# A change to a kernel

A Trainium2 kernel in raw Bass. Each change is traced through the code before it is run; then its result is given, and at the end why.

## The inputs

The reference program's inputs, by name, type and shape:

~~~text
x: float32 [2, 512, 1024]
ctx_4096: float32 [2, 1024, 1024]
L0_attn_attn_qkvw: float32 [1024, 3072]
L0_attn_attn_qkvb: float32 [3072]
L0_attn_attn_ow: float32 [1024, 1024]
L0_attn_attn_ob: float32 [1024]
L0_xattn_x1_scale: float32 [1]
L0_xattn_x1_zp: float32 [1]
L0_xattn_x2_scale: float32 [1]
L0_xattn_x2_zp: float32 [1]
L0_ffn_W_base: float32 [1024, 1024]
L0_ffn_b_base: float32 [1024]
L0_ffn_W_router: float32 [8, 1024]
L0_ffn_A: float32 [8, 16, 1024]
L0_ffn_B: float32 [8, 1024, 16]
~~~

## The kernel

This version passes the check below. Parts that the changes do not touch are left out, as marked.

~~~python
import concourse.bass as bass
from concourse import mybir
from concourse.alu_op_type import AluOpType as ALU
from contextlib import ExitStack
def decoder_layer(nc, xT, x, wqkv, qkvb, ow, ob, ctx_in, scales, wbT, bb, art, bt, out):
    f32, f32r, bf16, u32 = mybir.dt.float32, mybir.dt.float32r, mybir.dt.bfloat16, mybir.dt.uint32
    ACT = mybir.ActivationFunctionType
    AX = mybir.AxisListType.X
    P = 128
    H = x.shape[1]
    TOK = x.shape[0]
    NB = ctx_in.shape[0]
    S = TOK // NB
    KT = H // P
    HD = 32
    HPG = P // HD
    G = H // P
    QT = S // P
    NS = HPG * QT
    UNITS = G * NB
# ... lines 21 to 28 left out
    PACK_HI2, PACK_LO, SHIFT = HD, 2 * HD, 3 * HD
    NT = TOK // P
    PACK_INC = 6 * 16
    FIRST = KT - 1
    es = ExitStack()
    with es:
        KB = 1024
        base = 16512
        def at(name, off, shape, dt):
            return nc.alloc_sbuf_tensor_at(name, shape, dt, offset=base + int(off * KB))
        big_hi = at("big_hi", 0, [P, KT, H], f32r)
        big_lo = at("big_lo", 32, [P, KT, H], f32r)
        big_raw = at("big_raw", 32, [P, KT, H], f32)
# ... lines 42 to 48 left out
        qp = at("qp", 108, [P, 2, HPG, S], f32r)
# ... lines 50 to 60 left out
        m_row = at("m_row", 190.75, [NS, 2, P], f32r)
        bias = at("bias", 191.875, [P, G, 3], f32)
        c_raw = at("c_raw", 192, [P, H], f32)
        ob_sb = at("ob_sb", 200, [P, H], f32)
        c_q = at("c_q", 204, [P, H], bf16)
        m_col = at("m_col", 206, [P, NS], f32)
        sc = at("sc", 206.0625, [P, 12], f32)
        consts = at("consts", 206.125, [P, 4], f32)
# ... lines 69 to 88 stand in the diff
        c1_sum = at("c1_sum", 191.75, [P, 2], f32)
        x2T = at("x2T", 64, [P, KT, P], f32)
        x2T_hi = [at(f"x2T_hi{q}", 68 + 4 * q, [P, KT, P], f32r) for q in range(2)]
        x2T_lo = [at(f"x2T_lo{q}", off, [P, KT, P], f32r) for q, off in enumerate((76, 104))]
        art_sb = at("art_sb", 108, [P, KT, ER + NE], f32)
        bt_hi = at("bt_hi", 112.25, [P, H], f32r)
        bt_lo = at("bt_lo", 116.25, [P, H], f32r)
# ... lines 96 to 99 left out
        bt_raw = at("bt_raw", 100, [P, H], f32)
        xb = at("xb", 180, [P, 2, H], f32)
        x2s = at("x2s", 192, [P, 2, H], f32)
        bb_sb = at("bb_sb", 200, [P, H], f32)
        banks = [es.enter_context(nc.psum_tensor(f"bank{i}", [P, 512], f32)) for i in range(8)]
        PROJ0, PROJ1, ST0, CTX = 0, 1, 4, 6
        MAX = (2, 3, 7)
        def rows_bank(s):
# ... lines 108 to 123 stand in the diff
        max_mm rowmax m_mm m_hi_ok m_ok shift_in st_mm exp_ok sum_ok pv_mm r_ok r_mm r_row_ok r_out r_in ctx_ok
        ctx_out const_ok idb_ok ctxq_in ctxq_1 ctxq_2 ctxq_ok c2_out ow_hi ow_lo wb_in const_w
        cs_mm corr_ok sc_ok
        cx_pool cx_hi_ok cx_lo_ok cx_split cx7_hi cx7_lo xr_ok a_half a_mm r1_half r1_ok st1 mv1 ve1 rstd1 nm1 x1_ok qp1 qp2 c1_ok tr_mm c1T_ok
# ... lines 128 to 131 left out
        sem = {n: es.enter_context(nc.semaphore(n)) for n in names}
        big_in = [[es.enter_context(nc.semaphore(f"big_in{b}_{k}")) for k in range(KT)] for b in range(NB)]
        c2_in = [es.enter_context(nc.semaphore(f"c2_in{b}")) for b in range(NB)]
        wv_in = es.enter_context(nc.semaphore("wv_in"))
        by_parity = {n: [es.enter_context(nc.semaphore(f"{n}_{q}")) for q in range(2)]
# ... lines 137 to 152 left out
            return s < UNITS, 1 <= s <= UNITS, s >= 2
        def divides(s):
# ... lines 155 to 160 stand in the diff
        def bank(i, lo=0, hi=512):
            return banks[i][:, lo:hi]
        @block.sync
        def _(sp):
            def load_x(b, k):
                sp.dma_start(big_raw[:, k, b * S:(b + 1) * S], xT[k * P:(k + 1) * P, b * S:(b + 1) * S]).then_inc(big_in[b][k], 16)
            wq_v = wqkv.rearrange("g p a k c -> g p (a k c)")
            for k in range(KT):
                sp.dma_start(w_raw[:, 0:2, k], wqkv[0, :, 0:2, k]).then_inc(big_in[0][k], 16)
# ... lines 170 to 177 left out
            def pack(s, par, j, which):
                rows = slice(j * HD, (j + 1) * HD)
                if which == "q":
                    parts = ((qp, 0, q_hi), (qp, PACK_HI2, q_lo), (qp, PACK_LO, q_hi))
                else:
                    parts = ((kp, 0, k_hi), (kp, PACK_HI2, k_hi), (kp, PACK_LO, k_lo))
                if not isinstance(s, int) or s >= 2:
                    sp.wait_ge(sem["st_mm"], NS * (s - 2) + QT * (j + 1))
                for dst, row, src in parts:
# ... lines 187 to 197 stand in the diff
            def store_recip(u):
                wait_alone(sp, sem["r_row_ok"], u + 1)
                if not isinstance(u, int) or u >= 1:
                    wait_alone(sp, sem["r_in"], 16 * HPG * u)
                sp.dma_start(r_d, r_row[:, :]).then_inc(sem["r_out"], 16)
            def spread_recip(u):
                wait_alone(sp, sem["r_out"], 16 * (u + 1))
                if not isinstance(u, int) or u >= 1:
                    wait_alone(sp, sem["ctx_ok"], u)
                for j in range(HPG):
                    sp.dma_start(r_all[j * HD:(j + 1) * HD, :], r_heads[j:j + 1, :].to_broadcast([HD, S])).then_inc(sem["r_in"], 16)
# ... lines 209 to 213 left out
            def step(s, par, g):
                proj, maxima, finish = stages(s)
# ... lines 216 to 220 left out
                def load_w():
                    if begin:
                        sp.wait_ge(sem["wq_lo"], KT)
                    wait_alone(sp, sem["w_split"], 3 * (g + 1) - 1 + FIRST)
# ... lines 225 to 232 stand in the diff
                    store_recip(s - 2)
                if proj:
                    wait_alone(sp, sem["lo_ok"], 2 * s + 1)
# ... lines 236 to 241 stand in the diff
                    if begin:
# ... lines 243 to 247 left out
                    if 2 not in early:
# ... lines 249 to 254 stand in the diff
                        pack(s, par, 3, "q")
# ... lines 256 to 261 left out
                if isinstance(s, int) and s == 1:
                    sp.dma_start(ob_sb[:, :], ob.rearrange("(a n) -> a n", a=1).to_broadcast([P, H])).then_inc(sem["const_w"], 16)
# ... lines 264 to 267 left out
            with sp.Fori(2, G - 1) as g:
                step(2 * g, 0, g)
# ... lines 270 to 282 stand in the diff
                    sp.wait_ge(sem["r1_ok"], n - 1)
                sp.dma_start(xres[:, q, :], x[n * P:(n + 1) * P, :]).then_inc(by_parity["xr_in"][q], 16)
            def store_x2(n):
                sp.wait_ge(sem["x2_ok"], n + 1)
                sp.dma_start(x2_d[n * P:(n + 1) * P, :], qtmp[:, n % 2, :]).then_inc(by_parity["x2_out"][n % 2], 16)
            def load_x2(n, par):
# ... lines 289 to 291 left out
                if isinstance(n, int):
                    sp.wait_ge(by_parity["x2_out"][par], 16 * (n // 2 + 1))
                sp.dma_start(x2s[:, par, :], x2_d[bass.ds(n * P, P), :]).then_inc(by_parity["x2_in"][par], 16)
# ... lines 295 to 317 stand in the diff
            load_residual(3)
            sp.wait_ge(sem["ctx_out"], 16 * (UNITS - 1))
            load_tile(4)
            sp.wait_ge(sem["a_mm"], 2)
            load_c2(1)
            load_tile(5)
            load_residual(4)
            for k in range(KT):
                sp.dma_start(wb_raw[:, k], wbT[k * P:(k + 1) * P, 0:S]).then_inc(sem["wb_in"], 16)
# ... lines 327 to 335 left out
            load_residual(7)
            store_x2(3)
            sp.wait_ge(sem["xr_ok"], NT)
            sp.dma_start(bb_sb[:, :], bb.rearrange("(a n) -> a n", a=1).to_broadcast([P, H])).then_inc(sem["bt_in"], 16)
            store_x2(4)
            sp.wait_ge(sem["cx_split"], NT // 2)
# ... lines 342 to 349 stand in the diff
            load_x2(3, 1)
# ... lines 351 to 353 left out
            for q in range(2):
                sp.wait_ge(by_parity["x2_out"][q], 16 * NT // 2)
            with sp.Fori(2, NT // 2) as i:
# ... lines 357 to 361 left out
            for half, done in ((1, "o_second"), (0, "o_first")):
                cols = slice(half * 512, (half + 1) * 512)
                sp.wait_ge(sem[done], 1)
                sp.dma_start(out[(NB * S - P):NB * S, cols], r3[:, 1, cols]).then_inc(by_parity["o_out"][1], 16)
            for q in range(2):
                sp.wait_ge(by_parity["o_out"][q], 16 * NT // 2 + 16 * q)
        @block.tensor
        def _(pe):
            def split_mm(dst, lhs, rhs, k, last_k, first=None):
                for n, (a, b) in enumerate(((0, 0), (0, 1), (1, 0))):
# ... lines 372 to 377 stand in the diff
                        pe.wait_ge(sem["cx_lo_ok"], n + 1)
                    else:
                        pe.wait_ge(sem["cx_split"], n + 1 - NT // 2)
                    if n == 1:
                        pe.wait_ge(sem["v_ok"], UNITS)
                    elif n == 2:
                        pe.wait_ge(sem["ctx_ok"], UNITS - 1)
                    elif n == 3:
                        pe.wait_ge(sem["r1_ok"], 1)
                    elif n >= 4:
                        pe.wait_ge(sem["r1_ok"], n - 2 if n == 4 else n - 1)
# ... lines 389 to 395 stand in the diff
                if n == 0:
                    pe.wait_ge(sem["ow_lo"], h * KT + k + 1)
                if k == KT - 1 and n < NT // 2:
                    pe.wait_ge(sem["cx7_lo"], n + 1)
                home = n if n < 2 else 2 + n % 2
                mm = split_mm(bank(out_banks[n][h]), (cx_hi[home][:, k, :], cx_lo[home][:, k, :]),
# ... lines 402 to 404 left out
            def step(s, par, g):
                proj, maxima, finish = stages(s)
# ... lines 407 to 427 left out
                            pe.wait_ge(sem["w_split"], k + 1)
                        elif k == 0:
                            pe.wait_ge(sem["w_split"], FIRST + 2)
                    elif k == 0:
                        pe.wait_ge(sem["w_split"], 3 * g + piece + FIRST)
# ... lines 433 to 447 left out
                def score(n):
# ... lines 449 to 459 stand in the diff
                    if proj:
# ... lines 461 to 463 left out
                    nc.tensor.transpose(banks[rows_bank(s)][0:NS, 0:P], m_col[:, :], ident[:, :]).then_inc(sem["m_mm"], 1)
# ... lines 465 to 471 left out
                def score_t(n):
                    j, t = n // QT, n % QT
                    if n == 0:
                        pe.wait_ge(sem["shift_in"], 32 * (s - 1))
                        if isinstance(s, int) and s == 2:
                            pe.wait_ge(sem["plus_ok"], 1)
                            pe.wait_ge(sem["vT_ok"], 2)
                    if n >= 2:
                        pe.wait_ge(sem["exp_ok"], NS * (s - 2) + n - 1)
                    nc.tensor.matmul(bank(ST0 + n % 2), kp[0:SHIFT + 2, par, j, t * P:(t + 1) * P],
                                     qp[0:SHIFT + 2, par, j, :], start=True, stop=True).then_inc(sem["st_mm"], 1)
                def context():
# ... lines 484 to 490 stand in the diff
                        pe.wait_ge(sem["exp_ok"], NS * (s - 1) - QT + t + 1)
                        for j in range(HPG):
                            mm = nc.tensor.matmul(banks[context_bank(s - 2)][j * HD:(j + 1) * HD, :], v_nat[:, par, t, j * HD:(j + 1) * HD],
# ... lines 494 to 521 stand in the diff
                early = isinstance(s, int) and 1 <= s <= 2
# ... lines 523 to 530 left out
                if first:
                    for k in range(KT):
                        project(k)
                        project(KT + k)
# ... lines 535 to 541 stand in the diff
                    if proj and q % 2 == 0:
                        project(q // 2)
                    if maxima and done < NS and q == score_slot(done, second):
                        score(done)
# ... lines 546 to 553 stand in the diff
                    context()
# ... lines 555 to 694 left out
        def _(act):
# ... lines 696 to 704 left out
            nc.scalar.activation(w_hi[:, 2].rearrange("p k c -> p (k c)"), w_raw[:, 2].rearrange("p k c -> p (k c)"), ACT.Identity).then_inc(sem["wv_hi"], 1)
            def step(s, par, g):
                proj, maxima, finish = stages(s)
                prev = not isinstance(s, int) or s >= 1
                def exp_scores(i):
                    j, t = i // QT, i % QT
                    act.wait_ge(sem["st_mm"], NS * (s - 2) + i + 1)
                    if i == 0 and (not isinstance(s, int) or s >= 3):
                        act.wait_ge(sem["pv_mm"], s - 2)
# ... lines 714 to 725 stand in the diff
                    if isinstance(s, int) and s == 0 and q in (16, 33):
# ... lines 727 to 735 left out
                if proj:
# ... lines 737 to 741 left out
                    nc.scalar.activation(vT[:, :], bank(ST0 if isinstance(s, int) and s <= 1 else PROJ1), ACT.Identity,
                                         bias=bias[:, bass.ds(g, 1), 2:3].rearrange("p a b -> p (a b)")).then_inc(sem["vT_ok"], 1)
# ... lines 744 to 747 left out
            with act.Fori(2, G - 1) as g:
                step(2 * g, 0, g)
                step(2 * g + 1, 1, g)
            step(UNITS - 2, 0, G - 1)
            step(UNITS - 1, 1, G - 1)
            step(UNITS, 0, G)
            step(UNITS + 1, 1, G)
            def split_cx(n):
# ... lines 756 to 768 stand in the diff
                if n == 0:
                    act.wait_ge(sem["ctx_out"], 16 * (UNITS - 1))
# ... lines 771 to 774 left out
                nc.scalar.activation(c1[:, :], quant[:, :], ACT.Identity, bias=consts[:, 3:4], accum_out=c1_sum[:, n % 2:n % 2 + 1]).then_inc(sem["c1_ok"], 1)
# ... lines 776 to 780 left out
            def scale_product(m):
# ... lines 782 to 785 left out
                for h in range(2):
                    last = nc.scalar.activation(qtmp[:, m % 2, h * 512:(h + 1) * 512], bank(product_banks[h]), ACT.Identity,
                                                scale=sc[:, 5:6], bias=kcol[:, 1:2])
                last.then_inc(sem["t_ok"], 1)
            def normalise_x2(m):
                act.wait_ge(sem["nm2"], m + 1)
                nc.scalar.activation(qtmp[:, m % 2, :], x1s[m % 4][:, :], ACT.Identity, scale=mv[:, 1 + m % 2, 2:3], bias=mv[:, 1 + m % 2, 3:4]).then_inc(sem["x2_ok"], 1)
            def round_wb(h, k):
                cols = slice(h * 512, (h + 1) * 512)
                if h == 0:
                    act.wait_ge(sem["wb_in"], 16 * KT)
# ... lines 797 to 803 stand in the diff
                act.wait_ge(sem["xt_mm"], n + 1)
# ... lines 805 to 807 left out
                for h in range(2):
                    mm = nc.scalar.activation(x2T[:, 4 * h:4 * h + 4, :].rearrange("p k c -> p (k c)"), bank(into[h]), ACT.Copy)
                mm.then_inc(sem["xt_ok"], 1)
            def exp_logits(n):
                act.wait_ge(sem["rv3"], n + 1)
                nc.scalar.activation(rt[:, 8:16], rt[:, 0:8], ACT.Exp, bias=rt[:, 16:17]).then_inc(sem["re_ok"], 1)
# ... lines 814 to 887 left out
        def _(pool):
# ... lines 889 to 896 left out
                nc.gpsimd.tensor_tensor(w_lo[:, piece], w_raw[:, piece], w_hi[:, piece].bitcast(f32), ALU.subtract).then_inc(sem["w_split"], 1)
# ... lines 898 to 901 left out
                nc.gpsimd.tensor_tensor(w_lo[:, 1, k], w_raw[:, 1, k], w_hi[:, 1, k].bitcast(f32), ALU.subtract).then_inc(sem["w_split"], 1)
# ... lines 903 to 914 left out
            nc.gpsimd.tensor_tensor(w_lo[:, 2], w_raw[:, 2], w_hi[:, 2].bitcast(f32), ALU.subtract).then_inc(sem["w_split"], 1)
            pool.wait_ge(sem["w_split"], FIRST + 2)
            nc.gpsimd.memset(kp[SHIFT:SHIFT + 2, :, :, :].bitcast(f32), 1.0).then_inc(sem["plus_ok"], 1)
            pool.wait_ge(sem["plus_ok"], 1)
            def step(s, par, g):
                proj, maxima, finish = stages(s)
# ... lines 921 to 924 left out
                if proj:
                    wait_alone(pool, sem["ctxq_in"], 16 * (s + 1))
                    if isinstance(s, int) and s == 0:
                        pool.wait_ge(sem["sc_ok"], 3)
                    nc.gpsimd.tensor_scalar(c_raw[:, :], c_raw[:, :], sc[:, 6:7], sc[:, 3:4], ALU.mult, ALU.add).then_inc(sem["ctxq_1"], 1)
                if split:
                    if not second:
                        split_w(g + 1, 0, 3 * s + 1)
                    split_w(g + 1, 1, 3 * s + 2)
# ... lines 934 to 940 stand in the diff
            def split_tile(n):
                home, q, ks = n if n < 2 else 2 + n % 2, n % 2, slice(0, KT - 1)
                pool.wait_ge(by_parity["a_in"][q], 16 * (n // 2 + 1))
                if n == 0:
                    pool.wait_ge(sem["ctxq_ok"], UNITS)
                elif n == 1:
                    pool.wait_ge(sem["proj_done"], 3 * UNITS)
                elif n == 2:
# ... lines 949 to 957 stand in the diff
            split_tile(0)
            split_tile(1)
# ... lines 960 to 966 stand in the diff
                pool.wait_ge(by_parity["xr_in"][n % 2], 16 * (n // 2 + 1))
                nc.gpsimd.tensor_tensor(xres[:, n % 2, :], xres[:, n % 2, :], ob_sb[:, :], ALU.add).then_inc(sem["xr_ok"], 1)
            def rstd(ve, ok, n, row):
                pool.wait_ge(sem[ve], n)
                nc.gpsimd.tensor_tensor(mv[:, row, 2:3], mv[:, row, 1:2], consts[:, 0:1], ALU.pow).then_inc(sem[ok], 1)
            def add_correction(m):
                pool.wait_ge(sem["corr_ok"], m // (NT // 2) + 1)
                pool.wait_ge(sem["qp1"], m + 1)
                nc.gpsimd.tensor_tensor(x1s[m % 4][:, :], x1s[m % 4][:, :], corr[:, m // (NT // 2), :], ALU.add).then_inc(sem["x1c_ok"], 1)
            def split_wb(h, k):
                cols = slice(h * 512, (h + 1) * 512)
                pool.wait_ge(sem["wb_hi"], h * KT + k + 1)
                raw = big_raw[:, k, cols] if h else wb_raw[:, k, :]
                nc.gpsimd.tensor_tensor(big_lo[:, k, cols], raw, big_hi[:, k, cols].bitcast(f32), ALU.subtract).then_inc(sem["wb_lo_odd"], 1)
            def add_bias(n, par, i):
                pool.wait_ge(by_parity["x2_in"][par], 16 * (i + 1))
                if not isinstance(n, int) or n >= 2:
                    pool.wait_ge(sem["r3_ok"], n - 1)
                elif n == 1:
# ... lines 986 to 997 stand in the diff
            add_correction(0)
            rstd1(2)
# ... lines 1000 to 1002 left out
            rstd1(3)
# ... lines 1004 to 1040 left out
        def _(dve):
# ... lines 1042 to 1062 left out
                nc.vector.tensor_scalar(sc[:, 8:9], sc[:, 3:4], 0.0, QMAX, ALU.max, ALU.min).then_inc(sem["sc_ok"], 1)
                dve.wait_ge(sem["sc_ok"], 1)
                nc.vector.tensor_scalar(sc[:, 7:9], sc[:, 7:9], MAGIC, -MAGIC, ALU.add, ALU.add).then_inc(sem["sc_ok"], 1)
                dve.wait_ge(sem["sc_ok"], 2)
                nc.vector.tensor_tensor(sc[:, 9:10], sc[:, 7:8], sc[:, 1:2], ALU.subtract)
                nc.vector.tensor_tensor(sc[:, 10:11], sc[:, 8:9], sc[:, 3:4], ALU.subtract).then_inc(sem["sc_ok"], 1)
                dve.wait_ge(sem["sc_ok"], 3)
                for n in range(2):
                    last = nc.vector.tensor_scalar(consts[:, 1 + n:2 + n], sc[:, 7 + n:8 + n], MAGIC, None, ALU.add)
                last.then_inc(sem["sc_ok"], 1)
                dve.wait_ge(sem["sc_ok"], 4)
            def divide(u):
                dve.wait_ge(sem["r_in"], 16 * HPG * (u + 1))
                dve.wait_ge(sem["pv_mm"], u + 1)
                if isinstance(u, int) and u >= UNITS - 1:
                    dve.wait_ge(sem["ctx_out"], 16 * (u - 1))
                elif not isinstance(u, int) or u >= 1:
                    dve.wait_ge(sem["ctx_out"], 16 * u)
                nc.vector.tensor_tensor(ctxs[:, :], bank(context_bank(u)), r_all[:, :], ALU.mult).then_inc(sem["ctx_ok"], 1)
            def invert_sums(u, q):
                dve.wait_ge(sem["sum_ok"], NS * (u + 1))
# ... lines 1084 to 1089 left out
                    dve.wait_ge(sem["r_out"], 16 * u)
                nc.vector.tensor_copy(r_row[:, :], banks[CTX][0:NS, P:2 * P]).then_inc(sem["r_row_ok"], 1)
            def step(s, par, g):
                proj, maxima, finish = stages(s)
# ... lines 1094 to 1118 left out
                        dve.wait_ge(sem["pv_mm"], s - 2)
# ... lines 1120 to 1123 left out
                if divides(s):
                    divide(s - 3)
                if finish:
                    invert_sums(s - 2, par)
                for n in range(NS):
                    if maxima:
# ... lines 1130 to 1136 stand in the diff
                        copy_recip(s - 2)
                    if proj and n in (5, 11):
# ... lines 1139 to 1176 left out
            def split_last_group(n):
                home, cols = n if n < 2 else 2 + n % 2, slice(n * P, (n + 1) * P)
                if n == 3:
                    dve.wait_ge(sem["st_mm"], NS * UNITS)
                nc.vector.tensor_copy(cx_hi[home][:, KT - 1, :], ctxs[:, cols]).then_inc(sem["cx7_hi"], 1)
                dve.wait_ge(sem["cx7_hi"], n + 1)
                nc.vector.tensor_tensor(cx_lo[home][:, KT - 1, :], ctxs[:, cols], cx_hi[home][:, KT - 1, :].bitcast(f32), ALU.subtract).then_inc(sem["cx7_lo"], 1)
            invert_sums(UNITS - 1, 1)
            divide(UNITS - 2)
            dve.wait_ge(sem["ctx_ok"], UNITS - 1)
            split_last_group(0)
            copy_recip(UNITS - 1)
            split_last_group(1)
# ... lines 1190 to 1203 stand in the diff
                last.then_inc(sem[a], 1)
                aggregate(row, n, a, b, c)
            def aggregate(row, n, a, b, c):
                wait_alone(dve, sem[a], n)
                nc.vector.bn_aggr(mv[:, row, 0:2], st[:, min(row, 1)].rearrange("p a b -> p (a b)")).then_inc(sem[b], 1)
                dve.wait_ge(sem[b], n)
                nc.vector.tensor_scalar(mv[:, row, 1:2], mv[:, row, 1:2], EPS, None, ALU.add).then_inc(sem[c], 1)
            def minus_mean(row, n, ok, done):
                dve.wait_ge(sem[ok], n)
# ... lines 1213 to 1218 stand in the diff
                    cols = slice(h * 512, (h + 1) * 512)
                    dve.wait_ge(sem["a_mm" if h else "a_half"], n + 1)
# ... lines 1221 to 1227 stand in the diff
            def row_correction(m):
                dve.wait_ge(sem["c1_ok"], m + 1)
                if m >= 1:
                    dve.wait_ge(sem["t_ok"], m)
                nc.vector.tensor_scalar(kcol[:, 0:1], c1_sum[:, m % 2:m % 2 + 1], sc[:, 10:11], sc[:, 11:12], ALU.mult, ALU.add).then_inc(sem["k1"], 1)
                dve.wait_ge(sem["k1"], m + 1)
                nc.vector.tensor_scalar(kcol[:, 1:2], kcol[:, 0:1], sc[:, 5:6], None, ALU.mult).then_inc(sem["kc_ok"], 1)
# ... lines 1235 to 1255 left out
            def route(n):
# ... lines 1257 to 1281 left out
                nc.vector.tensor_tensor(hw[:, :].rearrange("p (e r) -> p e r", r=R), banks[hidden_bank][:, 0:ER].rearrange("p (e r) -> p e r", r=R),
                                        rt[:, 24:32].unsqueeze(2).to_broadcast([P, NE, R]), ALU.mult).then_inc(sem["hw_ok"], 1)
            def split_hw(n):
# ... lines 1285 to 1287 left out
                nc.vector.tensor_copy(hwT_hi[:, :], banks[hw_bank][:, 0:P]).then_inc(sem["hwthi_ok"], 1)
# ... lines 1289 to 1301 stand in the diff
            quantise(1)
            residual_sum(2)
# ... lines 1304 to 1306 left out
            residual_sum(3)
# ... lines 1308 to 1415 left out
def kernel(x, ctx_4096, L0_attn_attn_qkvw, L0_attn_attn_qkvb, L0_attn_attn_ow, L0_attn_attn_ob,
# ... lines 1417 to 1421 left out
    P = 128
    B, S, H = x.shape
    G = H // P
# ... lines 1425 to 1438 left out
    E, R, _ = L0_ffn_A.shape
# ... lines 1440 to 1448 left out
~~~

## The check

Each version is built for the chip and then run in the instruction-level simulator with its race detector on. The run must end, and the outputs must be finite and agree with the reference within bounds. A version can fail by a data race, a semaphore race, a deadlock, NaN or inf, wrong values, a read of memory that it has not written, or a refusal by the build. The simulator fills memory that was never written with NaN and refuses most reads of bytes that still belong to an earlier tile.

## Change 1, to the kernel above

~~~diff
--- before.py
+++ after.py
@@ -69,20 +69,20 @@
         onesb = at("onesb", 206.15625, [P, P], bf16)
         iota = at("iota", 206.40625, [P, NE], f32)
         st = at("st", 206.4375, [P, 2, 2, 6], f32)
-        mv = at("mv", 191.78125, [P, 3, 4], f32)
+        mv = at("mv", 191.78125, [P, 4, 4], f32)
         kcol = at("kcol", 206.5625, [P, 2], f32)
         rt = at("rt", 206.59375, [P, 40], f32)
         ridx = at("ridx", 206.75, [P, NE], u32)
         c2 = at("c2", 64, [P, NB, KT, H], bf16)
         c1T = at("c1T", 96, [P, 2, KT, P], bf16)
-        cx_raw = at("cx_raw", 100, [P, 2, KT, P], f32)
+        cx_raw = [at(f"cx_raw{q}", off, [P, KT, P], f32) for q, off in enumerate((88, 92, 100, 104))]
         homes = [(192, 196), (80, 84), (108, 112), (116, 120)]
         cx_hi = [at(f"cx_hi{q}", a, [P, KT, P], f32r) for q, (a, _) in enumerate(homes)]
         cx_lo = [at(f"cx_lo{q}", b, [P, KT, P], f32r) for q, (_, b) in enumerate(homes)]
-        quant = at("quant", 124, [P, H], f32)
+        quant = at("quant", 140, [P, H], f32)
         qtmp = at("qtmp", 132, [P, 2, H], f32)
-        xres = at("xres", 140, [P, 2, H], f32)
-        x1s = [at(f"x1s{q}", off, [P, H], f32) for q, off in enumerate((172, 176, 148, 152))]
+        xres = at("xres", 124, [P, 2, H], f32)
+        x1s = [at(f"x1s{q}", off, [P, H], f32) for q, off in enumerate((176, 172, 148, 152))]
         wb_raw = at("wb_raw", 156, [P, KT, H // 2], f32)
         corr = at("corr", 180, [P, NB, H], f32)
         c1 = at("c1", 188, [P, H], bf16)
@@ -108,16 +108,18 @@
             return CTX if isinstance(s, int) and s == UNITS else PROJ0
         def context_bank(u):
             return MAX[1] if isinstance(u, int) and u == UNITS - 2 else CTX
-        out_banks = ((1, 2), (0, 7), (3, 4), (1, 2), (0, 7), (1, 2), (0, 7), (1, 2))
-        sum_banks = ((5, 6), (0, 7))
+        out_banks = ((1, 7), (0, 2), (3, 4), (1, 7), (0, 2), (1, 7), (0, 2), (1, 7))
+        sum_banks = ((5, 6), (0, 2))
         product_banks, c1_bank = (5, 6), 3
-        base_banks, x2_banks, hidden_bank, hw_bank = ((0, 7), (1, 2)), (5, 6), 4, 3
-        first_x2_banks = (0, 7)
+        base_banks, x2_banks, hidden_bank, hw_bank = ((0, 2), (1, 7)), (5, 6), 4, 3
+        first_x2_banks = (0, 2)
         ctx_d = nc.dram_tensor("ctx_scratch", [H, TOK], f32).ap()
         c2_d = nc.dram_tensor("c2_scratch", [NB * KT, P, H], bf16).ap()
         x2_d = nc.dram_tensor("x2_scratch", [TOK, H], f32).ap()
         r_d = nc.dram_tensor("r_scratch", [NS, P], f32).ap()
         r_heads = r_d.rearrange("(j t) q -> j (t q)", t=QT)
+        ow_v = ow.rearrange("(k p) n -> p k n", p=P)
+        wb_v = wbT.rearrange("(k p) n -> p k n", p=P)
         ctx_v = ctx_d.rearrange("(k p) t -> p k t", p=P)
         ctx_tiles = ctx_in.rearrange("b (k p) n -> (b k) p n", p=P)
         names = """x_hi_ok x_lo_ok wq_hi wq_lo bias_in const_in w_in w_hi_ok w_split proj_done hi_ok lo_ok vT_ok vt_mm v_ok
@@ -155,6 +157,12 @@
             return not isinstance(s, int) or s >= 3
         def score_slot(n, second):
             return 6 + (34 * n + 14) // 15 if second else 2 + (38 * n + 14) // 15
+        def transposed_slot(n, third):
+            return 8 + (39 * n + 14) // 15 if third else 2 + 3 * n
+        def raw_home(n):
+            return n if n < 2 else 2 + n % 2
+        def max_bank(s, n):
+            return MAX[1 - n % 2] if isinstance(s, int) and s == UNITS else MAX[n % 3]
         def wait_alone(eng, semaphore, value):
             eng.wait_ge(semaphore, value)
             eng.sem_inc(sem["passed"], 1)
@@ -187,11 +195,18 @@
                     sp.dma_start(dst[row:row + HD, par, j, :].bitcast(f32), src[rows, :].bitcast(f32)).then_inc(packed[j], 16)
             def load_ow(h, projected):
                 sp.wait_ge(sem["proj_done"], projected)
-                for k in range(KT):
-                    sp.dma_start(big_raw[:, k, h * S:(h + 1) * S], ow[k * P:(k + 1) * P, h * S:(h + 1) * S]).then_inc(big_in[h][k], 16)
+                for k in range(0, KT, KT // 2):
+                    sp.dma_start(big_raw[:, k:k + KT // 2, h * S:(h + 1) * S], ow_v[:, k:k + KT // 2, h * S:(h + 1) * S]).then_inc(big_in[h][k], 16)
             def load_c2(b):
                 sp.wait_ge(sem["c2_out"], 16 * KT * (b + 1))
                 sp.dma_start(c2[:, b], c2_d[b * KT:(b + 1) * KT].rearrange("k p n -> p k n")).then_inc(c2_in[b], 16)
+            def load_tile(n):
+                q, ks = n % 2, KT - 1 if n < NT // 2 else KT
+                if 4 <= n < 6:
+                    sp.wait_ge(sem["cx_lo_ok"], n - 1)
+                elif n >= 6:
+                    sp.wait_ge(sem["cx_split"], n - 5)
+                sp.dma_start(cx_raw[raw_home(n)][:, 0:ks], ctx_v[:, 0:ks, n * P:(n + 1) * P]).then_inc(by_parity["a_in"][q], 16)
             def store_context(u, q, gu):
                 wait_alone(sp, sem["ctx_ok"], u + 1)
                 sp.dma_start(ctx_d[bass.ds(gu * P, P), q * S:(q + 1) * S], ctxs[:, :]).then_inc(sem["ctx_out"], 16)
@@ -225,8 +240,6 @@
                     sp.dma_start(w_raw[:].rearrange("p a k c -> p (a k c)"), wq_v[bass.ds(g + 1, 1)].rearrange("a p n -> (a p) n")).then_inc(sem["w_in"], 16)
                 if proj and not begin and par == 0 and (not isinstance(s, int) or s < UNITS - 2):
                     load_w()
-                if isinstance(s, int) and s == UNITS - 1:
-                    load_ow(0, 3 * s)
                 if divides(s) and (not isinstance(s, int) or s < UNITS):
                     store_context(s - 3, 1 - par, g - 2 + par)
                 if finish:
@@ -236,6 +249,11 @@
                     early = range(1 if begin else HPG if isinstance(s, int) and s < 2 else 2)
                     for j in early:
                         pack(s, par, j, "q")
+                if isinstance(s, int) and s == UNITS - 1:
+                    sp.wait_ge(sem["w_split"], 3 * G - 1 + FIRST)
+                    sp.wait_ge(sem["ctx_out"], 16 * (UNITS - 3))
+                    load_tile(0)
+                    load_tile(1)
                 if finish:
                     spread_recip(s - 2)
                 if proj:
@@ -249,6 +267,8 @@
                         pack(s, par, 2, "q")
                 if maxima:
                     store_shift(s, par)
+                if isinstance(s, int) and s >= UNITS - 2:
+                    load_ow(s + 2 - UNITS, 3 * s + 3)
                 if proj:
                     pack(s, par, 2, "k")
                     if 3 not in early:
@@ -270,13 +290,6 @@
                 step(2 * g + 1, 1, g)
             step(UNITS - 2, 0, G - 1)
             step(UNITS - 1, 1, G - 1)
-            def load_tile(n):
-                q, ks = n % 2, KT - 1 if n < NT // 2 else KT
-                if 2 <= n < 6:
-                    sp.wait_ge(sem["cx_lo_ok"], n - 1)
-                elif n >= 6:
-                    sp.wait_ge(sem["cx_split"], n - 5)
-                sp.dma_start(cx_raw[:, q, 0:ks], ctx_v[:, 0:ks, n * P:(n + 1) * P]).then_inc(by_parity["a_in"][q], 16)
             def load_residual(n):
                 q = n % 2
                 if n >= 2:
@@ -295,23 +308,19 @@
             def store(n, par):
                 wait_alone(sp, sem["o_ok"], n + 1)
                 sp.dma_start(out[bass.ds(n * P, P), :], r3[:, par, :]).then_inc(by_parity["o_out"][par], 16)
+            store_context(UNITS - 3, 1, G - 2)
+            store_recip(UNITS - 2)
+            spread_recip(UNITS - 2)
             for j in range(HPG):
                 sp.wait_ge(packed[j], PACK_INC * UNITS)
-            sp.wait_ge(sem["ctx_out"], 16 * (UNITS - 3))
-            load_tile(0)
-            load_tile(1)
-            store_context(UNITS - 3, 1, G - 2)
-            load_ow(1, 3 * UNITS)
-            store_recip(UNITS - 2)
-            spread_recip(UNITS - 2)
-            load_c2(0)
             load_tile(2)
             load_tile(3)
+            load_c2(0)
+            sp.wait_ge(sem["st_mm"], NS * (UNITS - 1))
+            load_residual(0)
             store_shift(UNITS, 0)
             store_recip(UNITS - 1)
             spread_recip(UNITS - 1)
-            sp.wait_ge(sem["pv_mm"], UNITS)
-            load_residual(0)
             load_residual(1)
             store_context(UNITS - 1, 1, G - 1)
             load_residual(2)
@@ -342,8 +351,8 @@
             sp.dma_start(bt_raw[:, :], bt).then_inc(sem["bt_in"], 16)
             sp.wait_ge(sem["a_mm"], NT)
             sp.dma_start(art_sb[:, :, :], art).then_inc(sem["art_in"], 16)
-            for k in range(KT):
-                sp.dma_start(big_raw[:, k, S:2 * S], wbT[k * P:(k + 1) * P, S:2 * S]).then_inc(big_in[1][k], 16)
+            for k in range(0, KT, KT // 2):
+                sp.dma_start(big_raw[:, k:k + KT // 2, S:2 * S], wb_v[:, k:k + KT // 2, S:2 * S]).then_inc(big_in[1][k], 16)
             store_x2(5)
             load_x2(2, 0)
             store_x2(6)
@@ -372,6 +381,7 @@
                     mm = nc.tensor.matmul(dst, lhs[a], rhs[b], start=(k == 0 and n == 0) if first is None else False,
                                           stop=(k == last_k and n == 2))
                 return mm
+            FIRST_HALVES = ((0, 0), (1, 0), (0, 1), (1, 1))
             def out_group(n, h, k):
                 if k == 0 and h == 0:
                     if n < NT // 2:
@@ -389,7 +399,7 @@
                     if n == 6:
                         pe.wait_ge(sem["corr_ok"], NB)
                 if k == 0 and h == 1:
-                    if n < 2:
+                    if n == 1:
                         pe.wait_ge(sem["sum_ok"], NS * UNITS)
                     elif n == 2:
                         pe.wait_ge(sem["exp_ok"], NS * UNITS)
@@ -449,11 +459,13 @@
                     j, t = n // QT, n % QT
                     if t == 0:
                         pe.wait_ge(packed[j], PACK_INC * s)
-                    if n >= 3:
+                    if n >= 2 and isinstance(s, int) and s == UNITS:
+                        pe.wait_ge(sem["sum_ok"], NS * (s - 1) + n - 1)
+                    elif n >= 3:
                         pe.wait_ge(sem["sum_ok"], NS * (s - 1) + n - 2)
                     elif n == 0 and (not isinstance(s, int) or s >= 2):
                         pe.wait_ge(sem["sum_ok"], NS * (s - 1))
-                    nc.tensor.matmul(bank(MAX[n % 3]), qp[0:SHIFT, 1 - par, j, t * P:(t + 1) * P],
+                    nc.tensor.matmul(bank(max_bank(s, n)), qp[0:SHIFT, 1 - par, j, t * P:(t + 1) * P],
                                      kp[0:SHIFT, 1 - par, j, :], start=True, stop=True).then_inc(sem["max_mm"], 1)
                 def maxima_to_rows():
                     pe.wait_ge(sem["rowmax"], NS * s)
@@ -484,7 +496,7 @@
                     pe.wait_ge(sem["v_ok"], s - 1)
                     pe.wait_ge(sem["r_row_ok"], s - 1)
                     if isinstance(s, int) and s == UNITS:
-                        pe.wait_ge(sem["sum_ok"], NS * (s - 1) + NS - 2)
+                        pe.wait_ge(sem["sum_ok"], NS * s - 1)
                     elif proj and divides(s):
                         pe.wait_ge(sem["ctx_ok"], s - 2)
                     for t in range(QT):
@@ -494,28 +506,27 @@
                                                   probs[:, j, t, :], start=(t == 0), stop=(t == QT - 1), skip_group_check=True)
                     mm.then_inc(sem["pv_mm"], 1)
                 def scores_and_first_tiles():
-                    groups = [(n, 0, k) for n in range(2) for k in range(KT - 1)]
+                    groups = [(n, h, k) for n, h in FIRST_HALVES[0:3] for k in range(KT - 1)]
                     done = 0
                     for n in range(NS):
                         score(n)
                         if n == 2:
                             recip_to_rows()
                         score_t(n)
-                        until = 0 if n < 6 else 2 * (n - 5) if n < 9 else n - 1 if n < NS - 1 else len(groups)
-                        while done < until:
+                        while NS * done < len(groups) * (n + 1):
                             out_group(*groups[done])
                             done += 1
                     maxima_to_rows()
                     context()
                 def last_scores_and_first_tiles():
-                    groups = [(n, 1, k) for n in range(2) for k in range(KT - 1)] + [(n, h, KT - 1) for n in range(2) for h in range(2)]
+                    groups = [FIRST_HALVES[3] + (k,) for k in range(KT - 1)] + [(n, h, KT - 1) for n in range(2) for h in range(2)]
                     for done in range(2):
                         out_group(*groups[done])
                     recip_to_rows()
                     done = 2
                     for n in range(NS):
                         score_t(n)
-                        while done < min(n + 3, len(groups)):
+                        while NS * done < len(groups) * (n + 2) and done < len(groups):
                             out_group(*groups[done])
                             done += 1
                     context()
@@ -535,7 +546,7 @@
                     for k in range(KT):
                         project(2 * KT + k)
                     return
-                done = 0
+                done, turned, third = 0, 0, isinstance(s, int) and s == 2
                 for q in range(3 * NS):
                     if early and q == KT:
                         transpose_v()
@@ -546,8 +557,9 @@
                         done += 1
                     if maxima and q == 3 * NS - 3:
                         maxima_to_rows()
-                    if finish and q % 3 == 2:
-                        score_t(q // 3)
+                    if finish and turned < NS and q == transposed_slot(turned, third):
+                        score_t(turned)
+                        turned += 1
                     if finish and q == 6:
                         recip_to_rows()
                 if finish:
@@ -714,12 +726,13 @@
                     nc.scalar.activation(probs[:, j, t, :], bank(ST0 + i % 2), ACT.Exp).then_inc(sem["exp_ok"], 1)
                 def exp_sum(n):
                     act.wait_ge(sem["rowmax"], NS * (s - 1) + n + 1)
-                    nc.scalar.activation(bank(MAX[n % 3]), bank(MAX[n % 3]), ACT.Exp, bias=m_col[:, n:n + 1],
+                    nc.scalar.activation(bank(max_bank(s, n)), bank(max_bank(s, n)), ACT.Exp, bias=m_col[:, n:n + 1],
                                          accum_out=l_col[:, 1 - par, n:n + 1]).then_inc(sem["sum_ok"], 1)
-                done = 0
+                done, turned, third = 0, 0, isinstance(s, int) and s == 2
                 for q in range(3, 3 * NS + 3):
-                    if finish and q % 3 == 0:
-                        exp_scores(q // 3 - 1)
+                    if finish and turned < NS and q == transposed_slot(turned, third) + 1:
+                        exp_scores(turned)
+                        turned += 1
                     if maxima and done < NS and q == (score_slot(done, isinstance(s, int) and s == 1) + 3 if proj else 3 * done + 3):
                         exp_sum(done)
                         done += 1
@@ -756,13 +769,15 @@
                 q = n % 2
                 act.wait_ge(by_parity["a_in"][q], 16 * (n // 2 + 1))
                 act.wait_ge(sem["a_mm"], n - 1)
-                nc.scalar.activation(cx_hi[2 + q][:].rearrange("p k c -> p (k c)"), cx_raw[:, q].rearrange("p k c -> p (k c)"), ACT.Identity).then_inc(sem["cx_hi_ok"], 1)
+                nc.scalar.activation(cx_hi[2 + q][:].rearrange("p k c -> p (k c)"), cx_raw[raw_home(n)][:].rearrange("p k c -> p (k c)"), ACT.Identity).then_inc(sem["cx_hi_ok"], 1)
             def normalise_x1(n):
                 act.wait_ge(sem["nm1"], n + 1)
-                nc.scalar.activation(x1s[n % 4][:, :], x1s[n % 4][:, :], ACT.Identity, scale=mv[:, 0, 2:3], bias=mv[:, 0, 3:4]).then_inc(sem["x1_ok"], 1)
+                nc.scalar.activation(x1s[n % 4][:, :], x1s[n % 4][:, :], ACT.Identity, scale=mv[:, 3 * (n % 2), 2:3], bias=mv[:, 3 * (n % 2), 3:4]).then_inc(sem["x1_ok"], 1)
                 act.wait_ge(sem["x1_ok"], n + 1)
                 if n >= 1:
                     act.wait_ge(sem["c1_ok"], n)
+                else:
+                    act.wait_ge(sem["pv_mm"], UNITS)
                 nc.scalar.activation(quant[:, :], x1s[n % 4][:, :], ACT.Relu, scale=sc[:, 4:5], bias=sc[:, 1:2]).then_inc(sem["qp1"], 1)
             def centre_c1(n):
                 act.wait_ge(sem["qp2"], n + 1)
@@ -797,7 +812,7 @@
                     act.wait_ge(sem["a_half"], NT)
                     raw = wb_raw[:, k, :]
                 else:
-                    act.wait_ge(big_in[1][k], 48)
+                    act.wait_ge(big_in[1][k // 4 * 4], 48)
                     raw = big_raw[:, k, cols]
                 nc.scalar.activation(big_hi[:, k, cols], raw, ACT.Identity).then_inc(sem["wb_hi"], 1)
             def copy_x2T(n, into=x2_banks):
@@ -934,7 +949,7 @@
                     split_w(g + 1, 2, 3 * s + 3)
             def split_ow(h, k):
                 cols = slice(h * S, (h + 1) * S)
-                pool.wait_ge(big_in[h][k], 48 - 16 * h)
+                pool.wait_ge(big_in[h][k // 4 * 4], 48 - 16 * h)
                 nc.gpsimd.tensor_scalar(big_hi[:, k, cols], big_raw[:, k, cols], 1.0, 0.0, ALU.mult, ALU.add).then_inc(sem["ow_hi"], 1)
                 pool.wait_ge(sem["ow_hi"], h * KT + k + 1)
                 nc.gpsimd.tensor_tensor(big_lo[:, k, cols], big_raw[:, k, cols], big_hi[:, k, cols].bitcast(f32), ALU.subtract).then_inc(sem["ow_lo"], 1)
@@ -949,9 +964,9 @@
                     pool.wait_ge(sem["pv_mm"], UNITS - 1)
                 else:
                     pool.wait_ge(sem["st_mm"], NS * UNITS)
-                nc.gpsimd.tensor_scalar(cx_hi[home][:, ks], cx_raw[:, q, ks], 1.0, 0.0, ALU.mult, ALU.add).then_inc(sem["cx_pool"], 1)
+                nc.gpsimd.tensor_scalar(cx_hi[home][:, ks], cx_raw[raw_home(n)][:, ks], 1.0, 0.0, ALU.mult, ALU.add).then_inc(sem["cx_pool"], 1)
                 pool.wait_ge(sem["cx_pool"], n + 1)
-                nc.gpsimd.tensor_tensor(cx_lo[home][:, ks], cx_raw[:, q, ks], cx_hi[home][:, ks].bitcast(f32), ALU.subtract).then_inc(sem["cx_lo_ok"], 1)
+                nc.gpsimd.tensor_tensor(cx_lo[home][:, ks], cx_raw[raw_home(n)][:, ks], cx_hi[home][:, ks].bitcast(f32), ALU.subtract).then_inc(sem["cx_lo_ok"], 1)
             steps_of(pool, step)
             for k in range(KT):
                 split_ow(0, k)
@@ -960,7 +975,6 @@
             for k in range(KT):
                 split_ow(1, k)
             split_tile(2)
-            split_tile(3)
             def residual(n):
                 if n == 0:
                     pool.wait_ge(sem["const_w"], 16)
@@ -986,12 +1000,13 @@
                     pool.wait_ge(sem["x1c_ok"], NT)
                 nc.gpsimd.tensor_tensor(xb[:, par, :], x2s[:, par, :], bb_sb[:, :], ALU.add).then_inc(sem["xb_ok"], 1)
             def rstd1(n):
-                rstd("ve1", "rstd1", n + 1, 0)
+                rstd("ve1", "rstd1", n + 1, 3 * (n % 2))
             def rstd2(m):
                 rstd("ve2", "rstd2", m + 1, 1 + m % 2)
             residual(0)
+            rstd1(0)
+            split_tile(3)
             residual(1)
-            rstd1(0)
             residual(2)
             rstd1(1)
             residual(3)
@@ -1130,7 +1145,7 @@
                         dve.wait_ge(sem["max_mm"], NS * (s - 1) + n + 1)
                         if n == 0 and (not isinstance(s, int) or s >= 2):
                             dve.wait_ge(sem["m_mm"], s - 1)
-                        nc.vector.reduce_max(m_col[:, n:n + 1], bank(MAX[n % 3]), AX, negate=True).then_inc(sem["rowmax"], 1)
+                        nc.vector.reduce_max(m_col[:, n:n + 1], bank(max_bank(s, n)), AX, negate=True).then_inc(sem["rowmax"], 1)
                     if early and n == 2:
                         copy_v()
                     if finish and n == 2:
@@ -1190,14 +1205,10 @@
             split_last_group(2)
             nc.vector.tensor_scalar(sc[:, 11:12], sc[:, 9:10], sc[:, 10:11], float(H), ALU.mult, ALU.mult).then_inc(sem["sc_ok"], 1)
             nc.vector.tensor_scalar(consts[:, 3:4], consts[:, 1:2], -1.0, None, ALU.mult).then_inc(sem["sc_ok"], 1)
-            split_last_group(3)
-            dve.wait_ge(sem["cx7_lo"], NT // 2)
-            divide(UNITS - 1)
-            dve.wait_ge(sem["sc_ok"], 6)
             def split_cx(n):
                 q = n % 2
                 dve.wait_ge(sem["cx_hi_ok"], n + 1 - NT // 2)
-                nc.vector.tensor_tensor(cx_lo[2 + q][:, :], cx_raw[:, q], cx_hi[2 + q][:, :].bitcast(f32), ALU.subtract).then_inc(sem["cx_split"], 1)
+                nc.vector.tensor_tensor(cx_lo[2 + q][:, :], cx_raw[2 + q][:, :], cx_hi[2 + q][:, :].bitcast(f32), ALU.subtract).then_inc(sem["cx_split"], 1)
             def stats(r, row, n, a, b, c):
                 for h in range(2):
                     last = nc.vector.bn_stats(st[:, min(row, 1), h, :], r[:, h * 512:(h + 1) * 512])
@@ -1213,6 +1224,8 @@
                 nc.vector.tensor_scalar(mv[:, row, 3:4], mv[:, row, 0:1], mv[:, row, 2:3], -1.0, ALU.mult, ALU.mult).then_inc(sem[done], 1)
             def residual_sum(n):
                 dve.wait_ge(sem["xr_ok"], n + 1)
+                if n == 0:
+                    dve.wait_ge(sem["r_out"], 16 * UNITS)
                 if n >= 4:
                     dve.wait_ge(sem["x2_ok"], n - 3)
                 for h in range(2):
@@ -1221,7 +1234,7 @@
                     nc.vector.tensor_tensor(x1s[n % 4][:, cols], bank(out_banks[n][h]), xres[:, n % 2, cols], ALU.add).then_inc(sem["r1_ok" if h else "r1_half"], 1)
                 dve.wait_ge(sem["r1_ok"], n + 1)
                 dve.wait_ge(sem["r1_half"], n + 1)
-                stats(x1s[n % 4], 0, n + 1, "st1", "mv1", "ve1")
+                stats(x1s[n % 4], 3 * (n % 2), n + 1, "st1", "mv1", "ve1")
             def quantise(n):
                 dve.wait_ge(sem["qp1"], n + 1)
                 nc.vector.tensor_scalar(quant[:, :], quant[:, :], QMAX, MAGIC, ALU.min, ALU.add).then_inc(sem["qp2"], 1)
@@ -1289,13 +1302,17 @@
                 dve.wait_ge(sem["hwthi_ok"], n + 1)
                 nc.vector.tensor_tensor(hwT_lo[:, :], banks[hw_bank][:, 0:P], hwT_hi[:, :].bitcast(f32), ALU.subtract).then_inc(sem["hwtlo_ok"], 1)
             def first_mean(n):
-                minus_mean(0, n + 1, "rstd1", "nm1")
+                minus_mean(3 * (n % 2), n + 1, "rstd1", "nm1")
             def second_mean(m):
                 minus_mean(1 + m % 2, m + 1, "rstd2", "nm2")
             residual_sum(0)
             first_mean(0)
+            split_last_group(3)
+            dve.wait_ge(sem["cx7_lo"], NT // 2)
+            divide(UNITS - 1)
+            dve.wait_ge(sem["sc_ok"], 6)
+            residual_sum(1)
             quantise(0)
-            residual_sum(1)
             first_mean(1)
             row_correction(0)
             column_correction(0)
~~~

### Trace

1. Hunks in order.
 - `mv` grows to four rows. `cx_raw` becomes four buffers at 88, 92, 100, 104 KB. `quant`, `xres` and `x1s` move.
 - `out_banks`, `sum_banks`, `base_banks` and `first_x2_banks` exchange banks 2 and 7. `ow_v`, `wb_v`, `transposed_slot`, `raw_home` and `max_bank` are new.
 - SP: `load_ow` and the second `wbT` load use two DMAs per half. `load_tile` waits on `cx_lo_ok` only for n = 4, 5. Tiles 0 and 1 load in step UNITS-1, and `load_ow` moves into steps UNITS-2 and UNITS-1. The tail is reordered.
 - PE: `sum_ok` wait in `out_group` now only for n = 1, two-bank scores at step UNITS, context wait, spread of the first tiles, slots for `score_t`.
 - ACT: `max_bank`, slots, `raw_home`, `mv` row, `pv_mm` wait before `quant`.
 - Pool: `big_in` index, `split_tile(3)` and `rstd1(0)` moved.
 - DVE: `split_last_group(3)` and `divide(UNITS-1)` moved behind `residual_sum(0)`, with a new `r_out` wait.

2. Space and rows. `mv` is 4·4·4 = 64 bytes from 191.78125 KB and ends at 191.84375, below `bias` at 191.875. Row 3 serves odd tiles; rows 1 and 2 stay with the second norm. `st[:, min(row, 1)]` puts row 3 into `st[:, 1]`, shared with the second norm, but both users are DVE and `aggregate` waits on `sem[b]` after reading it. This closes.

3. The two-DMA loads. Take H = 1024, TOK = 1024, NB = 2 as a working shape: KT = 8, S = 512, QT = 4, NS = 16, UNITS = 16. DMAs cover k = 0..3 on `big_in[h][0]` and 4..7 on `big_in[h][4]`. Half 0 reaches 16 + 16 + 16 = 48, half 1 reaches 32, then 48 with `wbT`. The waits on index `k // 4 * 4` for 48, 32 and 48 agree. Half 0 is loaded after `proj_done` 3·15, past unit 14, the last user of batch 0. Half 1 waits for 48. Both close.

4. Banks at step UNITS. Even n uses bank 3, odd n bank 2. `score(n)` waits for `sum_ok` NS·15 + n - 1, which covers sum n - 2. `context` writes bank 3 after `sum_ok` 16·16 - 1, so sum 14, the last in bank 3, is done. Group (0,1) uses bank 7, last read by the sums of unit 14, covered by the wait at n = 0. Group (1,1) uses bank 2 and waits for `sum_ok` NS·UNITS. Group (0,0) uses bank 1, PROJ1, which ACT reads for `vT`; the transpose waiting on that is in omitted lines, so nothing is asserted there.

5. First-tile schedule. `groups` holds 21 entries: seven each of (0,0), (1,0), (0,1). The loop issues while 16·done < 21·(n + 1). n = 0 issues done 0 and 1; n = 1 issues done 2; n = 5 (limit 126) reaches done 7, the first entry of tile 1; n = 15 (limit 336) reaches 21. The last-step list has 11 entries and also completes, since 160 < 187 at n = 15.

6. Moved memory. `xres` at 124 is loaded after `st_mm` NS·(UNITS-1). `quant` at 140 waits for `pv_mm` UNITS. `x1s[0]` at 176 is written before `divide(UNITS-1)` under an `r_out` wait; the earlier occupant is in omitted lines. `cx_raw` 0 and 1 at 88..96 overlap `c2[:, 1]` (80..96), but `load_c2(1)` follows `a_mm` 2. The `w_split` wait 3·G - 1 + FIRST is the full split count for the last group.

7. Could the moved DVE and Pool lines hang? `residual_sum(0)` needs `a_mm` 1, which needs `cx7_lo` 1, and `r_out` 16·UNITS, which needs `copy_recip(UNITS-1)`; both are earlier on DVE. `r_out` 16·UNITS follows from SP, whose tail does not need `divide(UNITS-1)` before `store_recip(UNITS-1)`. Pool's `rstd1(0)` needs `ve1` from that same DVE sum. No cycle appears.

8. The parity semaphore `a_in`. Tiles 0 and 2 increment `a_in[0]`; tiles 1 and 3 increment `a_in[1]`. Pool waits `by_parity["a_in"][q], 16 * (n // 2 + 1)`, so 16 for tiles 0 and 1. Formerly `if 2 <= n < 6` made tile 2 wait for `cx_lo_ok` 1 and tile 3 for `cx_lo_ok` 2, meaning Pool had passed the first wait. The condition is now `4 <= n < 6`. What orders the second load of each parity?

9. Tile 2. Before `load_tile(2)`, SP runs `store_recip(UNITS - 2)`, waiting for `r_row_ok` UNITS-1. That needs PE's `recip_to_rows()` at n == 2 of step UNITS. By step 5, out_group (0,0,0) precedes it and waits for `cx_lo_ok` 1. Pool has therefore passed `a_in[0]` ≥ 16. Parity 0 closes.

10. Tile 3. The same chain gives only `cx_lo_ok` 1 and `ow_lo` 3. Tile 1's first group is issued at n = 5, after `recip_to_rows`. Other SP waits in the tail before `load_tile(3)` are `ctx_ok` UNITS-2, `r_in`, `r_out`, and `packed[j]`; none comes from Pool's work after its wait for tile 1. On Pool, `split_tile(1)` comes after the operation that raises `cx_lo_ok` to 1, so that value says nothing of its `a_in[1]` wait.

11. Is the order supplied by both loads being on SP? The Trainium skill, on DMA, says that completion is not FIFO per issuing engine, and that two DMAs in flight on one semaphore can let a wait pass on the later one's early increments. Tile 1's load has no completion wait on SP. So `a_in[1]` ≥ 16 could be met by a mixture of tile 1's and tile 3's increments if nothing shows SP that tile 1's load is complete before it issues tile 3's. The two destinations (92 and 104 KB) are distinct, so the fault would lie in the semaphore itself.

12. Weighing. Counts, banks and the queue order hold where printed. The uncertain places are the occupant of 176..180 and the V transpose, both in omitted lines. The concrete fault is taken to be the dropped `cx_lo_ok` wait for tile 3: parity 0 is covered through `r_row_ok`, parity 1 by nothing found in steps 10 and 11. The forecast is a semaphore race on `a_in[1]`. What might spare it is that tile 1's load is issued much earlier, which is timing and not order.

Verdict before the run: it fails with a semaphore race (chance of passing: 30 in 100).

### Result

The version passed the check. It also gave the right result on a Trainium2 chip.

## Why change 1 passed

A near version failed with a data race:

~~~text
RaceCondition: Single-core race (core 0)
WRITE(mv_82) without proper synchronization with prior op READ(mv_82) which is Activation instruction #553, but this WRITE is only synchronized with Activation instructions through #552.
Prior Instruction I-4429 : ACT Activation wait:S[nm1]>=1 out=[dt.float32@x1s0_103_set:[[1024, 128], [1, 1024]]] in=[dt.float32@x1s0_103_set:[[1024, 128], [1, 1024]], dt.float32@mv_82_set+3:[[12, 128], [1, 1]], dt.float32@mv_82_set+2:[[12, 128], [1, 1]], 0] func=ActivationFunctionType.Identity  update:S[x1_ok]++1
[cut]
~~~

From that version to this one:

~~~diff
--- before.py
+++ after.py
@@ -70,5 +70,5 @@
         iota = at("iota", 206.40625, [P, NE], f32)
         st = at("st", 206.4375, [P, 2, 2, 6], f32)
-        mv = at("mv", 191.78125, [P, 3, 4], f32)
+        mv = at("mv", 191.78125, [P, 4, 4], f32)
         kcol = at("kcol", 206.5625, [P, 2], f32)
         rt = at("rt", 206.59375, [P, 40], f32)
@@ -773,5 +773,5 @@
             def normalise_x1(n):
                 act.wait_ge(sem["nm1"], n + 1)
-                nc.scalar.activation(x1s[n % 4][:, :], x1s[n % 4][:, :], ACT.Identity, scale=mv[:, 0, 2:3], bias=mv[:, 0, 3:4]).then_inc(sem["x1_ok"], 1)
+                nc.scalar.activation(x1s[n % 4][:, :], x1s[n % 4][:, :], ACT.Identity, scale=mv[:, 3 * (n % 2), 2:3], bias=mv[:, 3 * (n % 2), 3:4]).then_inc(sem["x1_ok"], 1)
                 act.wait_ge(sem["x1_ok"], n + 1)
                 if n >= 1:
@@ -1001,5 +1001,5 @@
                 nc.gpsimd.tensor_tensor(xb[:, par, :], x2s[:, par, :], bb_sb[:, :], ALU.add).then_inc(sem["xb_ok"], 1)
             def rstd1(n):
-                rstd("ve1", "rstd1", n + 1, 0)
+                rstd("ve1", "rstd1", n + 1, 3 * (n % 2))
             def rstd2(m):
                 rstd("ve2", "rstd2", m + 1, 1 + m % 2)
@@ -1235,5 +1235,5 @@
                 dve.wait_ge(sem["r1_ok"], n + 1)
                 dve.wait_ge(sem["r1_half"], n + 1)
-                stats(x1s[n % 4], 0, n + 1, "st1", "mv1", "ve1")
+                stats(x1s[n % 4], 3 * (n % 2), n + 1, "st1", "mv1", "ve1")
             def quantise(n):
                 dve.wait_ge(sem["qp1"], n + 1)
@@ -1303,5 +1303,5 @@
                 nc.vector.tensor_tensor(hwT_lo[:, :], banks[hw_bank][:, 0:P], hwT_hi[:, :].bitcast(f32), ALU.subtract).then_inc(sem["hwtlo_ok"], 1)
             def first_mean(n):
-                minus_mean(0, n + 1, "rstd1", "nm1")
+                minus_mean(3 * (n % 2), n + 1, "rstd1", "nm1")
             def second_mean(m):
                 minus_mean(1 + m % 2, m + 1, "rstd2", "nm2")
@@ -1311,4 +1311,5 @@
             dve.wait_ge(sem["cx7_lo"], NT // 2)
             divide(UNITS - 1)
+            dve.wait_ge(sem["sc_ok"], 6)
             residual_sum(1)
             quantise(0)
~~~

The place where the near version broke is `mv`, the per-tile statistics. The DVE order changed from `quantise(0)`, `residual_sum(1)` to `residual_sum(1)`, `quantise(0)`.

`quantise(0)` waits on `qp1`, which ACT raises only after its wait `act.wait_ge(sem["x1_ok"], n + 1)`. In the kernel before the change `quantise(0)` came before `residual_sum(1)` and so before `ve1` reached 2. Pool's `rstd1(1)` therefore could not overwrite `mv[:, 0, 2:3]` while `normalise_x1(0)` was reading it. After the swap, `ve1` = 2 no longer implies that read is finished.

The near version has the three-row `mv` and row 0 for every tile. Its message names the prior read: ACT #553, waiting on `nm1` >= 1, on `x1s0`, reading `mv` elements 2 and 3. The writer is cut off. Likely it is Pool's `pow` in `rstd1(1)`, because `bn_aggr` and the EPS add touch only elements 0 and 1, and `first_mean(1)` still follows `quantise(0)`.

This version keeps it right with `[P, 4, 4]` and `3 * (n % 2)`: tile 1 uses row 3. Row 0 returns with `residual_sum(2)`, after `quantise(0)`; row 3 with `residual_sum(3)`, after `quantise(1)`. The diff also adds `dve.wait_ge(sem["sc_ok"], 6)`, but every printed increment of `sc_ok` is DVE's own, so that wait does not order ACT's read of `mv`. The rule is the message's: a write must be synchronised with an earlier read of the same bytes.

The trace in hindsight. Step 1 lists the DVE moves without the swap of `quantise(0)` and `residual_sum(1)`. Step 2 looked at `mv` for space, for which tiles use which row and for `st[:, min(row, 1)]`; it never asked why row 3 exists. Step 7 tested the moved DVE lines for a hang only. The printed swap of `residual_sum(1)` before `quantise(0)`, set beside the `x1_ok` wait in `normalise_x1`, shows the risk, and the row index `3 * (n % 2)` shows its closure.

Steps 10 to 12 made the forecast out of `a_in[1]`. The dropped wait is real: `4 <= n < 6` no longer covers tile 3, but before `load_tile(3)` SP waits in `store_recip(UNITS - 2)` for the full `r_in` count of `spread_recip(UNITS - 3)`, which it issued after tile 1's load. The DMA page's warning is about two DMAs in flight on one semaphore; by the same page each engine's increment lands only after that engine's earlier writes, and both transfers use all 16 engines (128 and 32 partitions), so that wait shows tile 1's load complete before tile 3's is issued. But step 12 called the dropped wait the concrete fault and forecast that the check would report it. No message names `a_in`. The correct chip result alone would not exclude an unlucky mix of increments in another run; that order does.

To carry over. When a change moves one tile's statistics ahead of the wait that proved the previous tile's were read, check every later writer of that scratch row, on other engines too, and whether alternate rows replace the lost order.
